# A change to a kernel

A Trainium2 kernel in raw Bass. Each change is traced through the code before it is run; then its result is given, and at the end why.

## The inputs

From the reference program:

~~~python
kernel_name = 'mk_gnn_preln_d2_gnn_r8_7d0ddf'
~~~

The reference program's inputs, by name, type and shape:

~~~text
x: float32 [1250, 1024]
src: int32 [41250]
dst: int32 [41250]
edge_type_2: int32 [41250]
L0_gnn_ln_weight: float32 [1024]
L0_gnn_W_rel: float32 [2, 1024, 286]
L0_gnn_W_root: float32 [1024, 286]
L0_gnn_conv_bias: float32 [286]
L0_gnn_wo_weight: float32 [286, 1024]
L1_gnn_W: float32 [1024, 1024]
L1_gnn_a: float32 [1, 2048]
~~~

## The kernel

This version passes the check below. Parts that the changes do not touch are left out, as marked.

~~~python
import math
import concourse.bass as bass
from concourse import mybir
from contextlib import ExitStack
def rgcn_gat_kernel(nc, x, src, dst, edge_type, ln_weight, w_rel, w_root, conv_bias, wo_weight, w_gat, a_gat, out):
    F32, R32, BF16, F16 = mybir.dt.float32, mybir.dt.float32r, mybir.dt.bfloat16, mybir.dt.float16
    I32, U16 = mybir.dt.int32, mybir.dt.uint16
    ALU, ACT, AX = mybir.AluOpType, mybir.ActivationFunctionType, mybir.AxisListType.X
    N, D = x.shape
    E = src.shape[0]
    RELS, _, F = w_rel.shape
    P = 128
    T = 125
    TILES = N // T
    KT = D // P
    CHUNKS = E // T
    CG = 3
    CP = CHUNKS // CG
    WD = 5
    PAIR = 2 * T
    WINDOWS = N // WD
    BLOCKS = RELS * TILES
    WC = BLOCKS * WD
    SLOTS = 2
    SRCS = 128
# ... lines 26 to 29 left out
    GW = 5
    NG = T // (GW * WD)
    GC = GW * WC
# ... lines 33 to 36 left out
    FT = 127
    FR = F - 2 * FT
# ... lines 39 to 41 left out
    FB = F + FH + 1
# ... lines 43 to 45 left out
    CB = T + 1
    ROUND = 12582912.0
    EPS_LN, EPS_T5, EPS_GAT, SLOPE = 1e-5, 1e-6, 1e-5, 0.1
# ... lines 49 to 51 left out
    def data(t):
        return t + 1 + CREDIT
    def room(t):
        return t + 1
# ... lines 56 to 59 left out
    def done(n):
        return n + 1 + NG
    def place_in_ring(n):
        return n % (RING + MORE) if n >= RING + FIRST else n
    def buffer_free(n):
# ... lines 65 to 70 stand in the diff
        return 2 * t + h + 1
    def pieces(t):
        return ((0, HALF), (HALF, D)) if t < TILES - 1 else ((0, HALF), (HALF, HALF + HALF // 2), (HALF + HALF // 2, D))
# ... lines 74 to 86 left out
    ctx = ExitStack()
    with ctx:
        def sem(name):
            return ctx.enter_context(nc.semaphore(name))
        def sb(scope, name, shape, dt):
            return scope.enter_context(nc.sbuf_tensor(name, shape, dt))
# ... lines 93 to 99 stand in the diff
        mv = [sb(ctx, f"mv{b}", [T, 2], F32) for b in range(2)]
        ssq = [sb(ctx, f"ssq{b}", [T, 1], F32) for b in range(2)]
        dot = [sb(ctx, f"dot{b}", [T, 2], F32) for b in range(2)]
        logits = sb(ctx, "logits", [T, 2, TILES], F32)
# ... lines 104 to 122 left out
        adj0 = sb(zero_adj_of, "adj0", [T, BLOCKS, T], R32)
# ... lines 124 to 126 left out
        def lay(at, *rows):
            tensors = []
            for name, shape, dt in rows:
                place[name] = at
                with ExitStack() as here:
                    if at:
                        sb(here, f"below_{name}", [P, at // 2], BF16)
                    tensors.append(sb(here, name, shape, dt))
                at += -(-math.prod(shape[1:]) * (2 if dt in (BF16, F16, U16) else 4) // 32) * 32
            return tensors, at
# ... lines 137 to 139 left out
        pairs_of = lambda name, shape, dt: [(f"{name}{b}", shape, dt) for b in range(2)]
        small, at = lay(0, ("iota", [P, 2 * SRCS], F16), ("wkey", [P, 2, SLOTS * WINDOWS], F16), ("xkey", [T, 2, CHUNKS], F32), ("xlist", [T, CHUNKS], F32),
                        ("xiota", [T, GC], F16), ("xoff", [T, TILES * NG], F32), ("xhot", [T, XHOT], BF16), ("table", [1, 1], I32), ("ones_p", [P, 2], F32), ("found", [P, 1], F32), ("bias_b", [T, F], F32), ("root", [T, TILES, F], F32))
        iota, wkey, xkey, xlist, xiota, xoff, xhot, table, ones_p, found, bias_b, root = small
        (sum_16,), end1 = lay(place["xkey"], ("sum_16", [T, TILES, T], F16))
        (yT_hi2, yT_lo2), end3 = lay(place["xlist"], ("yT_hi2", [FT, len(FK), T], R32), ("yT_lo2", [FT, 2, T], R32))
        assert end3 <= place["xhot"]
        (ident_16,), end2 = lay(place["xhot"], ("ident_16", [P, P], F16))
        assert end1 <= place["xlist"] and end2 <= place["table"]
        xt, at = lay(at, *pairs_of("xt", [T, D], F32))
        (w_hi, hT_hi0, hT_hi1, hT_lo0, hT_lo1, junk, lnw, lnw_rows), end1 = lay(
            at, ("w_hi", [P, KT, 2, FB], R32), *pairs_of("hT_hi", [P, KT, T], R32), *pairs_of("hT_lo", [P, KT, T], R32),
# ... lines 152 to 158 stand in the diff
        (msg_hi, msg_lo), at = lay(h_end, ("msg_hi", [T, TILES, RELS, FP], R32), ("msg_lo", [T, TILES, RELS, F], R32))
        assert at - 8 * D >= place["msg_lo"] + 4 * 6 * RELS * F
        ahead, _ = lay(at - 8 * D, ("xt2", [T, D], F32), ("xt3", [T, D], F32))
        xt_of = lambda t: ahead[t - 2] if 2 <= t < AHEAD else xt[t % 2]
        (win, kk, woff, wid, iw, below, pick, few), end1 = lay(
            at, ("win", [T, 2, SPAN], F32), ("kk", [P, 3, SLOTS * WINDOWS], F32), ("woff", [P, SLOTS * WINDOWS], F32), ("wid", [T, 2], F32),
            ("iw", [CP, WINDOWS], F32), ("below", [CP, CG, WINDOWS], BF16), ("pick", [CP, CG, WINDOWS], BF16), ("few", [T, 2, T], F32))
        (ring,), at = lay(at, ("ring", [P, RING, GW, HOT], BF16))
        assert end1 <= at
        (w_lo, ht0, ht1), _ = lay(at, ("w_lo", [P, KT, 2, FB], R32), *pairs_of("ht", [T, D], F32))
# ... lines 169 to 171 left out
        late = [(f"wg{k}", [P, 2, D], R32) for k in range(4, KT)]
        (a_b, gT_hi1, gT_lo1, wg4, wg5, wg6, wg7, al_b, wg0, wg1, wg2, wg3), at = lay(
            h_end, ("a_b", [T, 2, D], F32), ("gT_hi1", [P, KT, T], R32), ("gT_lo1", [P, KT, T], R32), *late, ("al_b", [T, N], F32),
            *[(f"wg{k}", [P, 2, D], R32) for k in range(4)])
        wg = [wg0, wg1, wg2, wg3, wg4, wg5, wg6, wg7]
# ... lines 177 to 185 stand in the diff
        att, att_hi, att_lo, xr, hp = atts[0:2], atts[2:4], atts[4:6], [xr0, xr1], [hp0, hp1]
        al_at = h_end + 8192 + 2 * 4000 + 4 * 8192
        assert end1 <= al_at
        (em0, em1, rinv0, rinv1, asum0, asum1, some), end1 = lay(
            al_at + 5024, *pairs_of("em", [T, D], F32), *pairs_of("rinv", [T, 1], F32), *pairs_of("asum", [T, T], F32),
# ... lines 191 to 193 left out
        em, rinv, asum = [em0, em1], [rinv0, rinv1], [asum0, asum1]
        assert end1 <= at
        EARLY = TILES - 2
        ps = ctx.enter_context(nc.psum_tensor("ps", [P, 8, 512], F32))
        bank = lambda n, p, c: ps[0:p, n, 0:c]
# ... lines 199 to 202 left out
        def hots(n):
            at = place_in_ring(n)
            return (ring_first[:, n - RING] if RING <= n < RING + FIRST else ring[:, at] if at < RING else ring_more[:, at - RING])
        def counts_bank(n):
            return ps[0:T, n % 2, 0:GC].rearrange("p (n r d) -> p r n d", n=GW, d=WD)
        def columns(adj, b, g):
            first = T * b + GW * WD * g
            return adj[:, :, first:first + GW * WD].rearrange("p r (n d) -> p r n d", d=WD)
# ... lines 211 to 221 stand in the diff
        S["wraw_in"] = [sem(f"wraw_in{k}") for k in range(KT)]
        S["wo_in"] = [sem(f"wo_in{n}") for n in range(len(FK))]
        S["wg_in"] = [sem(f"wg_in{k}") for k in range(KT)]
        block = ctx.enter_context(nc.Block())
# ... lines 226 to 239 left out
        def _(sp):
# ... lines 241 to 342 left out
            def store(t, b):
                for h, ends in enumerate(pieces(t)):
                    cut = slice(*ends)
                    sp.wait_ge(S["res_rdy"], half(t, h))
                    move(row(out, t)[:, cut], xr[b][:, cut], ("out_done", b))
            for b in range(2):
                sp.sem_inc(S["out_done"][b], 64)
# ... lines 350 to 358 left out
        def _(pool):
            G = nc.gpsimd
            pool.sem_inc(S["xh_rdy"], CREDIT)
            pool.sem_inc(S["asum_rdy"], CREDIT)
# ... lines 363 to 368 stand in the diff
            rounding = dict(allow_small_or_imprecise_dtypes=True)
            G.memset(ones[:], 1.0)
            G.iota(iota[:], [[1, SRCS], [0, SLOTS]], base=0, channel_multiplier=0, **rounding)
            def residual(t, b, d):
                pool.wait_ge(S["h1_rdy"], data(t))
                G.tensor_tensor(xt_of(t)[:], ht[b][:], xt_of(t)[:], ALU.add).then_inc(S["xh_rdy"], 1)
            def more_constants():
# ... lines 376 to 383 left out
                G.iota(woff[:], [[0, SLOTS], [-WC, WINDOWS]], base=0, **whole)
                G.iota(xiota[:], [[1, GC]], base=0, **whole)
                G.iota(xoff[:], [[-GC, TILES * NG]], base=0, **whole).then_inc(S["more_consts"], 1)
            def gather_windows():
                pool.wait_ge(S["span_rdy"], 1)
# ... lines 389 to 394 stand in the diff
            more_constants()
            pipeline((residual, 0), steps=(AHEAD, TILES - 2))
            gather_windows()
            pipeline((residual, 0), steps=(TILES - 2, TILES))
            def att_sum(t, b, d):
                whole = att0 if t == 0 else att[b]
                pool.wait_ge(S["att_p"], data(t))
                pool.wait_ge(S["r_ps"], room(t))
                pool.wait_ge(S["asum_rdy"], room1(t))
                G.tensor_tensor(some[:], whole[:, 0:5], whole[:, 5:10], ALU.add).then_inc(S["sum_step"], 1)
                pool.wait_ge(S["sum_step"], 3 * t + 1)
                G.tensor_tensor(some[:, 0:2], some[:, 0:2], some[:, 2:4], ALU.add).then_inc(S["sum_step"], 1)
                pool.wait_ge(S["sum_step"], 3 * t + 2)
                G.tensor_tensor(some[:, 0], some[:, 0], some[:, 1], ALU.add).then_inc(S["sum_step"], 1)
                pool.wait_ge(S["sum_step"], 3 * t + 3)
                G.tensor_tensor(asum[b][:], some[:, 0], some[:, 4], ALU.add).then_inc(S["asum_rdy"], 1)
            pipeline((att_sum, 0))
        @block.scalar
        def _(act):
            A = nc.scalar
# ... lines 415 to 418 left out
            act.sem_inc(S["win_out"], NG)
# ... lines 420 to 424 left out
            def deviation(t, b):
                act.wait_ge(S["var_rdy"], data(t))
                A.activation(stats1[:, bass.ds(t, 1), 2], mv[b][:, 1:2], ACT.Sqrt,
                             bias=eps[0:T, 0:1]).then_inc(S["sd_rdy"], 1)
# ... lines 429 to 434 left out
            def mean_square(t, b):
# ... lines 436 to 439 left out
                A.activation(stats1[:, bass.ds(t, 1), 5], ssq[b][:], ACT.Sqrt,
                             bias=eps[0:T, 1:2], scale=1.0 / D).then_inc(S["rm_rdy"], 1)
# ... lines 442 to 502 left out
            def counts_evicted(t, b, g, usual=False):
# ... lines 504 to 515 left out
                A.copy(columns(adj_hi, b, g), bank_of).then_inc(S["win_out"], 1)
                if usual:
                    act.wait_ge(S["win_out"], done(n))
                    whole = lambda adj: adj[:, :, T * b + GW * WD * g:T * b + GW * WD * (g + 1)]
                    A.copy(whole(adj_16), whole(adj_hi).bitcast(F32)).then_inc(S["win_16"], 1)
            def split_wo_of(n):
                    act.wait_ge(S["wo_in"][n], 32)
                    A.copy(wo_hi[:, n, :], wo_raw[:, n, :]).then_inc(S["wo_hi_rdy"], 1)
            def split_wo():
# ... lines 525 to 527 left out
                A.copy(wo_mix[:], wo_rest[:]).then_inc(S["wo_hi_rdy"], 1)
            def counts_out(t, b, d, parts=range(3)):
                for c in parts:
                    act.wait_ge(S["c_ps"], 3 * t + c + 1 + 3 * CREDIT)
                    n = min(4, TILES - 4 * c)
# ... lines 533 to 540 stand in the diff
                    act.wait_ge(S["o_ps"], room1(t))
                    to = yT_hi
                for n, (k, size) in enumerate(FK):
                    last = A.activation(to[0:size, n, :], ps[0:size, 5, n * T:(n + 1) * T], ACT.Copy, bias=-1.0)
                last.then_inc(S["yT_hi_rdy"], 1)
            act.sem_inc(S["c_used"], 2 * CREDIT)
            def load_wg(k):
                if k == 1:
                    act.wait_ge(S["sum_16"], data(TILES - 1))
                if k == 4:
                    act.wait_ge(S["s_ps"], data(TILES - 1))
                act.dma_start(wg_raw[k][:], w_gat[k * P:(k + 1) * P, :]).then_inc(S["wg_in"][k], 16)
            def split_gat_weights(ks):
                for k in ORDER[ks.start:ks.stop]:
                    act.wait_ge(S["wg_in"][k], 16)
                    A.copy(wg[k][:, 0], wg_raw[k][:]).then_inc(S["wg_hi_rdy"], 1)
# ... lines 557 to 559 left out
            def deviation2(t, b):
                act.wait_ge(S["mv2_rdy"], data(t))
                A.activation(stats2[:, bass.ds(t, 1), 0], mv[b][:, 1:2], ACT.Sqrt, bias=eps[0:T, 0:1]).then_inc(S["sd2_rdy"], 1)
            def norm2(t, b):
                act.wait_ge(S["rstd2_rdy"], data(t))
                A.activation(x1t[b][:], x1t[b][:], ACT.Relu, bias=stats2[:, bass.ds(t, 1), 1],
                             scale=stats2[:, bass.ds(t, 1), 0]).then_inc(S["g1_rdy"], 1)
            def transposed2(t, b, d):
                act.wait_ge(S["gT_ps"], data(t))
                act.wait_ge(S["h_ps"], room(t))
                for h in range(2):
# ... lines 571 to 577 stand in the diff
                    broadcast_out(t - 1, 1 - b, 2 + (1 - b))
            def broadcast_out(t, b, n):
                act.wait_ge(S["al_ps"], data(t))
                A.copy(al_b[:, bass.ds(t * T, T)], bank(n, T, T)).then_inc(S["al_rdy"], 1)
            def weighed(t, b, d):
                act.wait_ge(S["att_v"], data(t))
                A.activation(att[b][:], att[b][:], ACT.Exp, scale=-1.0).then_inc(S["att_e"], 1)
            def split_att(t, b, d):
                act.wait_ge(S["att_p"], data(t))
                act.wait_ge(S["p_ps"], half_room(t, 1))
                A.copy(att_hi[b][:], att[b][:]).then_inc(S["att_hi_rdy"], 1)
# ... lines 589 to 595 stand in the diff
            def second_layer():
                pipeline((normed2, 0), (lambda t, b, d: transposed2(t, b, d) if t >= 2 else None, 1), (projected, 2), steps=(2, TILES))
                transposed2(TILES - 1, 1, TILES // 2 - 1)
                back_to_exp()
                act.wait_ge(S["first_v"], 1)
                A.activation(att0[:, 0:EARLY], att0[:, 0:EARLY], ACT.Exp, scale=-1.0).then_inc(S["first_e"], 1)
                projected(TILES - 2, 0, TILES // 2 - 1)
                act.wait_ge(S["first_p"], 1)
                A.copy(att0_hi[:, 0:EARLY], att0[:, 0:EARLY]).then_inc(S["first_hi"], 1)
                projected(TILES - 1, 1, TILES // 2 - 1)
                act.wait_ge(S["att_v"], data(0))
                A.activation(att0[:, EARLY:TILES], att0[:, EARLY:TILES], ACT.Exp, scale=-1.0).then_inc(S["att_e"], 1)
                act.wait_ge(S["att_p"], data(0))
                A.copy(att0_hi[:, EARLY:TILES], att0[:, EARLY:TILES]).then_inc(S["att_hi_rdy"], 1)
                weighed(1, 1, 0)
                split_att(1, 1, 0)
                broadcast_out(TILES - 1, 1, 3)
                weighed(2, 0, 1)
                normalised(0, 0, 0)
                pipeline((weighed, 0), (split_att, 1), (normalised, 2), steps=(3, TILES + 1))
            with act.If_eq(flag, 0):
                act.wait_ge(S["g_ps"], data(TILES - 1))
                A.copy(ident_16[:], ident[:])
                act.sem_inc(S["win_out"], NG)
                act.sem_inc(S["win_16"], NG)
                tile = lambda t: (t, t % 2, t // 2)
                def evicted(t, *groups):
                    for g in groups:
                        counts_evicted(t, t % 2, g, True)
# ... lines 625 to 701 left out
        def _(dve):
            V = nc.vector
            dve.sem_inc(S["hot_used"], NG)
# ... lines 705 to 712 stand in the diff
            links = [0]
            def link(instruction):
                links[0] += 1
# ... lines 716 to 776 left out
                V.tensor_scalar(table[:], bank(6, 1, 1), -1.0, float(E), ALU.mult, ALU.add).then_inc(S["table_rdy"], 1)
# ... lines 778 to 787 left out
                dve.sem_inc(S["ticks"], 1)
# ... lines 789 to 832 left out
            def rows_of(n):
                to = hots(n)
# ... lines 835 to 857 left out
            split_weights(range(2, KT))
            mean_square(0)
            variance(2, 0)
# ... lines 861 to 867 stand in the diff
            moments(4, 0, 2)
            messages(1, 1, 0)
# ... lines 870 to 900 left out
            dve.sem_inc(S["sum_16"], CREDIT)
            def summed(t, b, d):
                mine = slice(T * b, T * (b + 1))
                dve.wait_ge(S["win_16"], done(nth(t, NG - 1)))
                dve.wait_ge(S["c_ps"], 3 * room1(t))
                V.tensor_tensor(sum_16[:], adj_16[:, 0:TILES, mine], adj_16[:, TILES:BLOCKS, mine], ALU.add).then_inc(S["sum_16"], 1)
            def split_wo():
                for n in range(2):
                    dve.wait_ge(S["wo_hi_rdy"], n + 1)
                    V.tensor_tensor(wo_lo[:, n, :], wo_raw[:, n, :], wo_hi[:, n, :].bitcast(F32),
                                    ALU.subtract).then_inc(S["wo_split"], 1)
                dve.wait_ge(S["wo_hi_rdy"], 3)
                middle = slice(FR, 2 * FR)
                V.tensor_tensor(wo_mix[middle, :], wo_rest[middle, :], wo_mix[middle, :].bitcast(F32), ALU.subtract).then_inc(S["wo_split"], 1)
            def z_of(t, b, d):
                dve.wait_ge(S["s_ps"], data(t))
                V.tensor_scalar(deg[:, 0], ps[0:T, 2:4, F], 1.0, None, ALU.max).then_inc(S["deg_rdy"], 1)
                dve.wait_ge(S["deg_rdy"], data(t))
                V.reciprocal(deg[:, 1], deg[:, 0]).then_inc(S["inv_rdy"], 1)
                dve.wait_ge(S["inv_rdy"], data(t))
# ... lines 921 to 934 stand in the diff
                    V.scalar_tensor_tensor(low[:, n, :], ps[0:FT, 5, n * T:(n + 1) * T], -1.0,
                                           high[:, n, :].bitcast(F32), ALU.add, ALU.subtract)
                lower = slice(2 * FR, 3 * FR)
                last = V.scalar_tensor_tensor(high[lower, 2, :], ps[lower, 5, 2 * T:3 * T], -1.0,
                                              high[lower, 2, :].bitcast(F32), ALU.add, ALU.subtract)
                last.then_inc(S["yT_lo_rdy"], 1)
            def output1(t, b, d):
                dve.wait_ge(S["o_ps"], data(t))
                dve.wait_ge(S["xb_in"][b], came(t, b))
                V.tensor_tensor(xt[b][:].rearrange("p (h n) -> p h n", h=2), ps[0:T, 6:8, :],
                                xt[b][:].rearrange("p (h n) -> p h n", h=2), ALU.add).then_inc(S["x1_rdy"], 1)
# ... lines 946 to 952 left out
                V.tensor_tensor(xt[b][:, cut], ps[0:T, 6 + h, :], xt[b][:, cut], ALU.add).then_inc(S["x1_rdy" if h else "x1_half"], 1)
# ... lines 954 to 960 left out
            def variance2(t, b):
                dve.wait_ge(S["mv2_rdy"], room1(t))
                dve.wait_ge(S["x1_in"][b], came(t, b))
                bn_tile(x1t[b], t, "bn2_rdy")
                dve.wait_ge(S["bn2_rdy"], data(t))
                dve.sem_inc(S["ticks"], 1)
                V.bn_aggr(mv[b][:], bn[:]).then_inc(S["mv2_rdy"], 1)
            def deviation2(t, b):
                dve.wait_ge(S["sd2_rdy"], data(t))
                V.reciprocal(stats2[:, bass.ds(t, 1), 0], stats2[:, bass.ds(t, 1), 0]).then_inc(S["rs2_rdy"], 1)
                dve.wait_ge(S["rs2_rdy"], data(t))
                V.scalar_tensor_tensor(stats2[:, bass.ds(t, 1), 1], mv[b][:, 0:1], -1.0,
                                       stats2[:, bass.ds(t, 1), 0], ALU.mult, ALU.mult).then_inc(S["rstd2_rdy"], 1)
            def transposed2(t, b, d):
# ... lines 975 to 978 left out
                last.then_inc(S["gT_lo_rdy"], 1)
# ... lines 980 to 982 left out
            def dots(t, b):
                dve.wait_ge(S["h_ps"], data(t))
# ... lines 985 to 996 stand in the diff
                hps = ps[0:T, 4 + 2 * b:6 + 2 * b, :]
                dve.wait_ge(S["h_act"], data(t))
                V.tensor_tensor(low, hps,
                                h_hi[:, bass.ds(t, 1), :].bitcast(F32).rearrange("p o (h n) -> p (o h) n", h=2), ALU.subtract).then_inc(S["h_dve"], 1)
            def first_scores(lo, hi, u, n, v):
                V.tensor_tensor(att0[:, lo:hi], al_b[:, 0:T].unsqueeze(1).broadcast_to([T, hi - lo, T]),
                                logits[:, 1, lo:hi].unsqueeze(2).broadcast_to([T, hi - lo, T]), ALU.add).then_inc(S[u], 1)
                dve.wait_ge(S[u], n)
                V.scalar_tensor_tensor(att0[:, lo:hi], att0[:, lo:hi], SLOPE, att0[:, lo:hi], ALU.mult, ALU.max).then_inc(S[v], 1)
            def first_weights(lo, hi, e, n, p):
                dve.wait_ge(S[e], n)
                V.scalar_tensor_tensor(att0[:, lo:hi], att0[:, lo:hi], FINITE, counts[:, lo:hi, 0:T], ALU.min, ALU.mult).then_inc(S[p], 1)
            def first_low(lo, hi, split, m):
                dve.wait_ge(S[split], m)
                return V.tensor_tensor(att0_lo[:, lo:hi], att0[:, lo:hi], att0_hi[:, lo:hi].bitcast(F32), ALU.subtract)
            def added(t, b):
                if t >= 3:
                    dve.wait_ge(S["att_lo_rdy"], room(t))
                    dve.wait_ge(S["asum_rdy"], room(t))
                dve.wait_ge(S["al_rdy"], data(t))
                V.tensor_tensor(att[b][:], al_b[:, bass.ds(t * T, T)].unsqueeze(1).broadcast_to([T, TILES, T]),
                                logits[:, 1, :].unsqueeze(2).broadcast_to([T, TILES, T]), ALU.add).then_inc(S["att_u"], 1)
            def sloped(t, b):
                dve.wait_ge(S["att_u"], data(t))
                V.scalar_tensor_tensor(att[b][:], att[b][:], SLOPE, att[b][:], ALU.mult, ALU.max).then_inc(S["att_v"], 1)
            def counted_in(t, b):
                dve.wait_ge(S["att_e"], data(t))
                V.scalar_tensor_tensor(att[b][:], att[b][:], FINITE, counts[:, :, bass.ds(t * T, T)], ALU.min, ALU.mult).then_inc(S["att_p"], 1)
            def low_part(t, b):
                dve.wait_ge(S["att_hi_rdy"], data(t))
                V.tensor_tensor(att_lo[b][:], att[b][:], att_hi[b][:].bitcast(F32), ALU.subtract).then_inc(S["att_lo_rdy"], 1)
            def scores(t, b, d):
                added(t, b)
                sloped(t, b)
            def weights(t, b, d):
                counted_in(t, b)
# ... lines 1033 to 1039 stand in the diff
                for h, ends in enumerate(pieces(t)):
                    cut = slice(*ends)
                    dve.wait_ge(S["p_ps"], half(t, h))
                    V.tensor_scalar(hp[b][:, cut], heads(b, h, ends), rinv[b][:, 0:1], 0.0, ALU.mult, ALU.max).then_inc(S["m_rdy"], 1)
                    dve.wait_ge(S["m_rdy"], half(t, h))
                    dve.wait_ge(S["xr_in"][b], came(t, b))
                    V.scalar_tensor_tensor(xr[b][:, cut], hp[b][:, cut], -1.0, xr[b][:, cut], ALU.add, ALU.add).then_inc(S["rr_rdy"], 1)
                    dve.wait_ge(S["rr_rdy"], half(t, h))
                    dve.wait_ge(S["el_rdy"], half(t, h))
                    V.scalar_tensor_tensor(xr[b][:, cut], em[b][:, cut], 1.0, xr[b][:, cut], ALU.min, ALU.add).then_inc(S["res_rdy"], 1)
            def second_layer():
# ... lines 1051 to 1055 left out
                dve.wait_ge(S["logit_rdy"], data(TILES - 3))
# ... lines 1057 to 1060 left out
                first_low(0, EARLY, "first_hi", 1).then_inc(S["first_lo"], 1)
                dots(TILES - 1, 1)
                dve.wait_ge(S["logit_rdy"], data(TILES - 1))
# ... lines 1064 to 1068 left out
                first_low(EARLY, TILES, "att_hi_rdy", data(0)).then_inc(S["att_lo_rdy"], 1)
# ... lines 1070 to 1075 left out
            with dve.If_eq(flag, 0):
                tile = lambda t: (t, t % 2, t // 2)
                def rows(t, *groups):
# ... lines 1079 to 1085 stand in the diff
                y_of(*tile(0))
                summed(*tile(1))
                split_wo()
# ... lines 1089 to 1128 left out
                dve.sem_inc(S["hot_used"], TILES * NG)
# ... lines 1130 to 1138 left out
                dve.sem_inc(S["sum_16"], TILES)
# ... lines 1140 to 1152 left out
        def _(pe):
            M = nc.tensor
            for n in ("hT_ps", "g_ps", "s_ps", "yT_ps", "o_ps", "gT_ps", "h_ps", "al_ps", "r_ps"):
                pe.sem_inc(S[n], CREDIT)
            pe.sem_inc(S["p_ps"], 2 * CREDIT)
            pe.sem_inc(S["c_ps"], 3 * CREDIT)
# ... lines 1159 to 1172 left out
            def windows_transposed():
                pe.wait_ge(S["win_in"], 32)
                for j in range(SLOTS):
                    for h in range(2):
                        at = j * WINDOWS + h * T
# ... lines 1178 to 1196 left out
            def products_of(t, k):
# ... lines 1198 to 1200 left out
                to, hi, lo = [bank(2 + 2 * t + n, T, FB) for n in range(2)], hT_hi[t][:, k, :], hT_lo[t][:, k, :]
# ... lines 1202 to 1263 left out
            last_products()
            pe.wait_ge(S["table_rdy"], 1)
            flag = beyond_flag(pe)
# ... lines 1267 to 1273 stand in the diff
                n = nth(t, g)
                pe.wait_ge(S["win_out"], bank_free(n))
                pe.wait_ge(S["win_lo"], bank_free(n))
                to, srcs, wide = ps[0:T, (NG * b + g) % 2, 0:GC], xhot[:, GC:GC + T], xhot[:, 0:GC]
                pe.wait_ge(S["x_ready"], n * CHUNKS + 1)
                M.matmul(to, srcs, wide, start=True, stop=False, skip_group_check=True).then_inc(S["x_used"], 1)
                with pe.Fori(1, CHUNKS) as k:
                    pe.wait_ge(S["x_ready"], n * CHUNKS + k + 1)
                    M.matmul(to, srcs, wide, start=False, stop=True, skip_group_check=True).then_inc(S["x_used"], 1)
            def rest_too(first, *groups):
                pe.wait_ge(S["win_lo"], first)
                for to, lhsT, rhs in groups:
                    M.matmul(to, lhsT, rhs, start=False, stop=True, skip_group_check=True)
            def summed(r, more=False, some=range(TILES)):
                def relation(t, b, d):
# ... lines 1289 to 1295 stand in the diff
                        pe.wait_ge(S["zz_rdy"], room1(t))
                    for s in some:
                        if not more and t == 0 and r == 0 and s == TILES - 1:
# ... lines 1299 to 1308 left out
                    if r == RELS - 1 and some[-1] == TILES - 1:
                        last.then_inc(S["s_ps"], 1)
                return relation
            def counts_transposed(more, parts=range(3)):
                def tile(t, b, d):
                    mine = slice(T * b, T * (b + 1))
                    for c in parts:
# ... lines 1316 to 1322 stand in the diff
                        else:
                            pe.wait_ge(S["yT_lo_rdy"], room1(t))
# ... lines 1325 to 1335 stand in the diff
                            for r in range(RELS):
                                if r == RELS - 1 and s == some[-1]:
                                    rest_too(done(nth(t, NG - 1)), *[(to[v], adj_lo[:, q * TILES + v, mine], ident_r[0:T, 0:CB])
                                                                    for v in some for q in range(RELS)])
                                last = M.matmul(to[s], adj_hi[:, r * TILES + s, mine], ident_r[0:T, 0:CB], start=(s == some[0] and r == 0),
                                                stop=(r == RELS - 1), skip_group_check=True)
                        last.then_inc(S["c_ps"], 1)
                return tile
            def y_transposed(t, b, d):
                pe.wait_ge(S["y_rdy"], data(t))
# ... lines 1346 to 1352 stand in the diff
                    if h == 0:
                        pe.wait_ge(S["yT_lo_rdy"], data(t))
                        pe.wait_ge(S["wo_split"], len(FK))
                    if halves and h == 0 and t == TILES - 1:
                        pe.wait_ge(S["x1_half"], 1)
                    elif h == 0 or halves and t == TILES - 1:
                        pe.wait_ge(S["x1_rdy"], room1(t))
                    cut = slice(HALF * h, HALF * (h + 1))
                    to = ps[0:T, 6 + h, :]
# ... lines 1362 to 1378 left out
            def products2(t, b, d):
                pe.wait_ge(S["gT_lo_rdy"], data(t))
                pe.wait_ge(S["h_dve"], room(t))
                if t < 2:
                    pe.wait_ge(S["x1_rdy"], data(TILES - 2 + t))
                for n, k in enumerate(ORDER):
                    if t == 0:
                        pe.wait_ge(S["wg_rdy"], n + 1)
                    for h in range(2):
                        cut = slice(HALF * h, HALF * (h + 1))
                        to, hi, lo = ps[0:T, 4 + 2 * b + h, :], gT_hi[b][:, k, :], gT_lo[b][:, k, :]
                        M.matmul(to, hi, wg[k][:, 0, cut], start=n == 0, stop=False)
                        M.matmul(to, hi, wg[k][:, 1, cut], start=False, stop=False)
                        last = M.matmul(to, lo, wg[k][:, 0, cut], start=False, stop=n == KT - 1)
                last.then_inc(S["h_ps"], 1)
# ... lines 1394 to 1406 stand in the diff
                M.matmul(to, hi[:, s, :], h_hi[:, s, cut], start=s == 0, stop=False)
                M.matmul(to, hi[:, s, :], h_lo[:, s, cut], start=False, stop=False)
                return M.matmul(to, lo[:, s, :], h_hi[:, s, cut], start=False, stop=s == TILES - 1)
            def gathered(t, b, d):
                if t == 0:
                    return
                pe.wait_ge(S["att_lo_rdy"], data(t))
                for h, ends in enumerate(pieces(t)):
# ... lines 1415 to 1417 left out
                    last.then_inc(S["p_ps"], 1)
                    if h == 0:
                        row_sum(t, b)
            def second_layer():
                pipeline((lambda t, b, d: transposed2(t, b, d) if t >= 2 else None, 1), (products2, 2))
                pe.wait_ge(S["h_dve"], data(TILES - 2))
                pe.wait_ge(S["first_lo"], 1)
# ... lines 1425 to 1436 left out
            with pe.If_eq(flag, 0):
                pe.sem_inc(S["hot_used"], NG)
# ... lines 1439 to 1441 left out
                half = TILES // 2
# ... lines 1443 to 1514 left out
~~~

## The check

Each version is built for the chip and then run in the instruction-level simulator with its race detector on. The run must end, and the outputs must be finite and agree with the reference within bounds. A version can fail by a data race, a semaphore race, a deadlock, NaN or inf, wrong values, a read of memory that it has not written, or a refusal by the build. The simulator fills memory that was never written with NaN and refuses most reads of bytes that still belong to an earlier tile.

## Change 1, to the kernel above

~~~diff
--- before.py
+++ after.py
@@ -65,6 +65,8 @@
         return done(n - RING - MORE)
     def bank_free(n):
         return done(n - 2)
+    def dots_done(t):
+        return 2 * t + 2
     def half(t, h):
         return 2 * t + h + 1 + 2 * CREDIT
     def half_room(t, h):
@@ -93,7 +95,7 @@
         ident = sb(ctx, "ident", [P, P], F32)
         ident_r = sb(ctx, "ident_r", [P, P], R32)
         ones = sb(ctx, "ones", [T, TILES * RELS], F32)
-        eps = sb(ctx, "eps", [P, 2], F32)
+        eps = sb(ctx, "eps", [P, 3], F32)
         stats1 = sb(ctx, "stats1", [T, TILES, 6], F32)
         stats2 = sb(ctx, "stats2", [T, TILES, 2], F32)
         bn = sb(ctx, "bn", [T, 2, 6], F32)
@@ -152,7 +154,7 @@
             ("junk", [T, D], BF16), ("lnw", [P, KT], F32), ("lnw_rows", [KT, P], F32))
         hT_hi, hT_lo = [hT_hi0, hT_hi1], [hT_lo0, hT_lo1]
         (wo_hi, wo_lo, wo_mix, wo_rest, yb, zb, eb, deg, yT_hi, yT_lo, adj_hi), end2 = lay(
-            at, ("wo_hi", [FT, 2, D], R32), ("wo_lo", [FT, 2, D], R32), ("wo_mix", [3 * FR, D], R32), ("wo_rest", [3 * FR, D], F32), ("yb", [T, F + 2 * FR], F32), ("zb", [T, F], F32), ("eb", [T, F], F32),
+            at, ("wo_hi", [FT, 2, D], R32), ("wo_lo", [FT, 2, D], R32), ("wo_mix", [3 * FR, D], R32), ("wo_rest", [3 * FR, D], F32), ("yb", [T, F], F32), ("zb", [T, F], F32), ("eb", [T, F], F32),
             ("deg", [T, 2, RELS], F32), ("yT_hi", [FT, len(FK), T], R32), ("yT_lo", [FT, 2, T], R32), ("adj_hi", [T, BLOCKS, PAIR], R32))
         (h_hi, h_lo), h_end = lay(0, ("h_hi", [T, TILES, D], R32), ("h_lo", [T, TILES, D], R32))
         assert end1 <= h_end and end2 <= h_end
@@ -177,9 +179,9 @@
         assert at >= lo_end and at >= end2
         (att0, att0_hi, att0_lo), end1 = lay(at, ("first_att", [T, TILES, T], F32), ("first_att_hi", [T, TILES, T], R32),
                                              ("first_att_lo", [T, TILES, T], R32))
-        (x1t0, x1t1, gT_hi0, gT_lo0, diag0, diag1), _ = lay(
-            at, *pairs_of("x1t", [T, D], F32), ("gT_hi0", [P, KT, T], R32), ("gT_lo0", [P, KT, T], R32), *pairs_of("diag", [T, T], F32))
-        x1t, gT_hi, gT_lo, diag = [x1t0, x1t1], [gT_hi0, gT_hi1], [gT_lo0, gT_lo1], [diag0, diag1]
+        (x1t0, x1t1, gT_hi0, gT_lo0), _ = lay(
+            at, *pairs_of("x1t", [T, D], F32), ("gT_hi0", [P, KT, T], R32), ("gT_lo0", [P, KT, T], R32))
+        x1t, gT_hi, gT_lo = [x1t0, x1t1], [gT_hi0, gT_hi1], [gT_lo0, gT_lo1]
         (*atts, xr0, xr1, hp0, hp1), end1 = lay(
             h_end, *pairs_of("att", [T, TILES, T], F32), *pairs_of("att_hi", [T, TILES, T], R32), *pairs_of("att_lo", [T, TILES, T], R32),
             *pairs_of("xr", [T, D], F32), *pairs_of("hp", [T, D], F32))
@@ -211,11 +213,11 @@
         names = """edges_in lnw_in lnw_ps w_split h1_rdy bias_in g_ps wo_split xh_rdy x1_rdy o_ps wg_rdy a_in gT_ps h_dve
             res_rdy zeros consts more_consts sd_rdy ssq_rdy rm_rdy hT_hi_rdy g_act win_out c_used e_rdy yT_hi_rdy
             g1_rdy gT_hi_rdy h_act att_e att_hi_rdy m_rdy asum_rdy sum_step el_rdy r_ps msgpad var_rdy rstd_rdy hT_ps wraw_hi rms_rdy
-            table_rdy x_used hot_used s_ps c_ps wo_hi_rdy z_rdy yT_ps rs2_rdy sd2_rdy wg_hi_rdy rstd2_rdy h_ps
+            table_rdy x_used hot_used s_ps c_ps wo_hi_rdy yT_ps rs2_rdy sd2_rdy wg_hi_rdy rstd2_rdy h_ps
             al_ps al_rdy att_v att_p p_ps rinv_rdy bn_rdy rs_rdy hT_lo_rdy g_dve win_lo deg_rdy inv_rdy
             z1_rdy zz_rdy y_rdy yT_lo_rdy bn2_rdy mv2_rdy gT_lo_rdy att_u att_lo_rdy den_rdy rr_rdy dchain
             last_in list_rdy list_out spans_out xlist_in picks_rdy rows_rdy span_rdy win_in wkeyp_rdy found_rdy total_rdy win_16 sum_16 zero_used zero_out x1_half o_half hot_ready x_ready dot_rdy
-            half_hT half_hi half_lo diag_rdy logit_rdy first_u first_v first_e first_p first_hi first_lo""".split() + ["ticks"]
+            bias_rdy half_hT half_hi half_lo logit_rdy first_u first_v first_e first_p first_hi first_lo sum_rdy""".split() + ["ticks"]
         S = {n: sem(n) for n in names}
         for n in ("x_in", "x_ahead", "xh_out", "xh_ahead", "xb_in", "x1_in", "xr_in", "x1_out", "out_done"):
             S[n] = [sem(f"{n}{b}") for b in range(2)]
@@ -363,6 +365,7 @@
             G.memset(ident[:], 0.0).then_inc(S["zeros"], 1)
             G.memset(eps[:, 0:1], EPS_LN)
             G.memset(eps[:, 1:2], EPS_T5)
+            G.memset(eps[:, 2:3], -1.0)
             pool.wait_ge(S["zeros"], 1)
             G.affine_select(out=ident[:], in_=ident[:], compare_op=ALU.not_equal, fill=1.0, base=0,
                             pattern=[[-1, P]], channel_multiplier=1).then_inc(S["consts"], 1)
@@ -389,6 +392,8 @@
                 pool.wait_ge(S["spans_out"], 16)
                 for h in range(2):
                     G.indirect_dma_start(win[:, h, :], None, spans_dram[:], bass.IndirectOffsetOnAxis(span_of[:, h:h + 1], 0)).then_inc(S["win_in"], 16)
+            pool.wait_ge(S["bias_in"], 16)
+            G.tensor_scalar(bias_b[:], bias_b[:], 1.0, None, ALU.add).then_inc(S["bias_rdy"], 1)
             pool.wait_ge(S["w_split"], KT - 1)
             for t in range(AHEAD):
                 residual(t, t % 2, t // 2)
@@ -533,8 +538,8 @@
                     A.copy(counts[:, bass.ds(t, 1), 4 * T * c:4 * T * c + n * T].rearrange("p o (n s) -> p (o n) s", s=T),
                            ps[0:T, 4 + c % 2, 0:n * CB].rearrange("p (n s) -> p n s", s=CB)[:, :, 0:T]).then_inc(S["c_used"], 1)
             def elu(t, b, d):
-                act.wait_ge(S["z_rdy"], data(t))
-                A.activation(eb[:], eb[:], ACT.Exp).then_inc(S["e_rdy"], 1)
+                act.wait_ge(S["zz_rdy"], data(t))
+                A.activation(eb[:], zb[:], ACT.Exp, bias=eps[0:T, 2:3]).then_inc(S["e_rdy"], 1)
             def y_split(t, b, d, to=None):
                 act.wait_ge(S["yT_ps"], data(t))
                 if to is None:
@@ -571,7 +576,7 @@
                     last = A.copy(gT_hi[b][:, 4 * h:4 * h + 4, :], tp_bank(h))
                 last.then_inc(S["gT_hi_rdy"], 1)
             def projected(t, b, d):
-                act.wait_ge(S["diag_rdy"], data(t))
+                act.wait_ge(S["dot_rdy"], dots_done(t))
                 A.copy(h_hi[:, bass.ds(t, 1), :].rearrange("p o (h n) -> p (o h) n", h=2),
                        ps[0:T, 4 + 2 * b:6 + 2 * b, :]).then_inc(S["h_act"], 1)
                 if not (t == 0):
@@ -589,7 +594,10 @@
             def normalised(t, b, d):
                 act.wait_ge(S["rinv_rdy"], data(t))
                 for h, (first, end) in enumerate(pieces(t)):
-                    act.wait_ge(S["m_rdy"], half(t, h))
+                    if t == TILES - 1:
+                        act.wait_ge(S["p_ps"], half(t, h))
+                    else:
+                        act.wait_ge(S["m_rdy"], half(t, h))
                     act.wait_ge(S["res_rdy"], half_room(t, min(h, 1)))
                     A.activation(em[b][:, first:end], heads(b, h, (first, end)), ACT.Exp,
                                  scale=rinv[b][:, 0:1]).then_inc(S["el_rdy"], 1)
@@ -705,8 +713,8 @@
             dve.sem_inc(S["win_lo"], NG)
             dve.sem_inc(S["x_used"], 1)
             for n in ("bn_rdy", "var_rdy", "rs_rdy", "rstd_rdy", "rms_rdy", "hT_lo_rdy", "g_dve", "deg_rdy", "inv_rdy", "z1_rdy",
-                      "zz_rdy", "z_rdy", "y_rdy", "yT_lo_rdy", "x1_rdy", "bn2_rdy", "mv2_rdy", "rs2_rdy", "rstd2_rdy", "gT_lo_rdy", "h_dve",
-                      "att_u", "att_v", "att_p", "att_lo_rdy", "den_rdy", "rinv_rdy", "logit_rdy", "diag_rdy"):
+                      "zz_rdy", "y_rdy", "yT_lo_rdy", "x1_rdy", "bn2_rdy", "mv2_rdy", "rs2_rdy", "rstd2_rdy", "gT_lo_rdy", "h_dve",
+                      "att_u", "att_v", "att_p", "att_lo_rdy", "den_rdy", "rinv_rdy", "logit_rdy"):
                 dve.sem_inc(S[n], CREDIT)
             for n in ("m_rdy", "rr_rdy", "res_rdy"):
                 dve.sem_inc(S[n], 2 * CREDIT)
@@ -861,7 +869,7 @@
             mean_square(1)
             deviation(2, 0)
             moments(3, 1, 1)
-            dve.wait_ge(S["bias_in"], 16)
+            dve.wait_ge(S["bias_rdy"], 1)
             messages(0, 0, 0)
             low_parts(2, 0)
             mean_square(2)
@@ -921,14 +929,9 @@
                 V.scalar_tensor_tensor(zb[:], bank(2, T, F), deg[:, 1, 0:1], root[:, bass.ds(t, 1), :], ALU.mult, ALU.add).then_inc(S["z1_rdy"], 1)
                 dve.wait_ge(S["z1_rdy"], data(t))
                 V.scalar_tensor_tensor(zb[:], bank(3, T, F), deg[:, 1, 1:2], zb[:], ALU.mult, ALU.add).then_inc(S["zz_rdy"], 1)
-                dve.wait_ge(S["zz_rdy"], data(t))
-                V.tensor_scalar(eb[:], zb[:], 0.0, None, ALU.min).then_inc(S["z_rdy"], 1)
             def y_of(t, b, d):
                 dve.wait_ge(S["e_rdy"], data(t))
-                V.scalar_tensor_tensor(yb[:, 0:F], zb[:], 0.0, eb[:], ALU.max, ALU.add)
-                again = lambda ap: ap[:, 2 * FT:F].unsqueeze(1).broadcast_to([T, 2, FR])
-                V.scalar_tensor_tensor(yb[:, F:F + 2 * FR].rearrange("p (j f) -> p j f", j=2), again(zb), 0.0, again(eb),
-                                       ALU.max, ALU.add).then_inc(S["y_rdy"], 1)
+                V.scalar_tensor_tensor(yb[:], eb[:], 1.0, zb[:], ALU.min, ALU.max).then_inc(S["y_rdy"], 1)
             def y_split(t, b, d, high=yT_hi, low=yT_lo):
                 dve.wait_ge(S["yT_hi_rdy"], data(t))
                 for n in range(2):
@@ -985,12 +988,11 @@
                 dve.wait_ge(S["a_in"], 32)
                 halves = lambda ap: ap.rearrange("p (h n) -> p h n", h=2)
                 hps = ps[0:T, 4 + 2 * b:6 + 2 * b, :]
+                dve.wait_ge(S["al_ps"], room(t))
                 for s in range(2):
                     V.tensor_tensor_reduce(out=halves(h_lo[:, TILES - 1, :]), in0=hps, in1=halves(a_b[:, s, :]), scale=1.0, scalar=0.0,
                                                   op0=ALU.mult, op1=ALU.add, accum_out=dot[b][:, s:s + 1]).then_inc(S["dot_rdy"], 1)
                     dve.wait_ge(S["dot_rdy"], 2 * t + s + 1)
-                dve.wait_ge(S["al_ps"], room(t))
-                V.tensor_scalar(diag[b][:], ident[0:T, 0:T], dot[b][:, 0:1], None, ALU.mult).then_inc(S["diag_rdy"], 1)
                 V.tensor_copy(logits[:, :, bass.ds(t, 1)], dot[b][:].unsqueeze(2)).then_inc(S["logit_rdy"], 1)
             def projected_low(t, b):
                 low = h_lo[:, bass.ds(t, 1), :].rearrange("p o (h n) -> p (o h) n", h=2)
@@ -1033,7 +1035,9 @@
                 low_part(t, b)
             def result(t, b, d):
                 dve.wait_ge(S["r_ps"], data(t))
-                V.tensor_scalar(rinv[b][:], ps[0:T, b, 0:1], EPS_GAT, None, ALU.add).then_inc(S["den_rdy"], 1)
+                V.tensor_reduce(rinv[b][:], ps[0:T, b, 0:T], AX, ALU.add).then_inc(S["sum_rdy"], 1)
+                dve.wait_ge(S["sum_rdy"], t + 1)
+                V.tensor_scalar(rinv[b][:], rinv[b][:], EPS_GAT, None, ALU.add).then_inc(S["den_rdy"], 1)
                 dve.wait_ge(S["den_rdy"], data(t))
                 V.reciprocal(rinv[b][:], rinv[b][:]).then_inc(S["rinv_rdy"], 1)
                 dve.wait_ge(S["rinv_rdy"], data(t))
@@ -1079,7 +1083,9 @@
                     if t < TILES:
                         for g in groups:
                             rows_of(nth(t, g))
-                dve.sem_inc(S["sum_16"], 1)
+                dve.wait_ge(S["zero_out"], NG)
+                both = adj0[:].bitcast(F32)
+                V.tensor_tensor(sum_16[:], both[:, 0:TILES], both[:, TILES:BLOCKS], ALU.add).then_inc(S["sum_16"], 1)
                 rows(2, 0, 1, 2, 3)
                 z_of(*tile(0))
                 rows(2, 4)
@@ -1267,7 +1273,10 @@
             def counted(t, *groups):
                 for g in groups:
                     n = nth(t, g)
-                    pe.wait_ge(S["win_out"], bank_free(n))
+                    if n < NG + 2:
+                        pe.wait_ge(S["zero_out"], n - 1)
+                    else:
+                        pe.wait_ge(S["win_out"], bank_free(n))
                     pe.wait_ge(S["hot_ready"], n + 1)
                     windows_counted(n).then_inc(S["hot_used"], 1)
             def all_counted(t, b, g):
@@ -1289,7 +1298,10 @@
                     mine = slice(T * b, T * (b + 1))
                     counts_in = done(nth(t, NG - 1))
                     if r == 0:
-                        pe.wait_ge(S["win_out"], counts_in)
+                        if more or t > 0:
+                            pe.wait_ge(S["win_out"], counts_in)
+                        else:
+                            pe.wait_ge(S["zero_out"], NG)
                         pe.wait_ge(S["z1_rdy"], room1(t))
                         pe.wait_ge(S["g_dve"], data(TILES - 1 if more else TILES - 2))
                     else:
@@ -1316,7 +1328,7 @@
                         if c == 0:
                             if more:
                                 pe.wait_ge(S["win_out"], done(nth(t, NG - 1)))
-                            elif t > 0:
+                            else:
                                 pe.wait_ge(S["sum_16"], data(t))
                         if c != 1:
                             pe.wait_ge(S["c_used"], 3 * t + c // 2 + 3 * CREDIT)
@@ -1325,11 +1337,6 @@
                         some = range(4 * c, min(4 * c + 4, TILES))
                         to = {s: ps[0:T, 4 + c % 2, (s % 4) * CB:(s % 4 + 1) * CB] for s in some}
                         for s in some:
-                            if not more and t == 0:
-                                for r in range(RELS):
-                                    last = M.matmul(to[s], adj0[:, r * TILES + s, :], ident_r[0:T, 0:CB], start=(s == some[0] and r == 0),
-                                                    stop=(r == RELS - 1), skip_group_check=True)
-                                continue
                             if not more:
                                 last = M.matmul(to[s], sum_16[:, s, :], ident_16[0:T, 0:CB], start=s == some[0], stop=True, skip_group_check=True)
                                 continue
@@ -1346,7 +1353,7 @@
                 pe.wait_ge(S["c_used"], 3 * t + 2 + 3 * CREDIT)
                 for n in range(2):
                     M.transpose(ps[0:FT, 5, n * T:(n + 1) * T], yb[:, n * FT:(n + 1) * FT], ident[0:T, 0:T])
-                last = M.transpose(ps[0:3 * FR, 5, 2 * T:3 * T], yb[:, 2 * FT:F + 2 * FR], ident[0:T, 0:T])
+                last = M.transpose(ps[0:3 * FR, 5, 2 * T:3 * T], yb[:, 2 * FT:F].unsqueeze(1).broadcast_to([T, 3, FR]), ident[0:T, 0:T])
                 last.then_inc(S["yT_ps"], 1)
             def output1(h, halves=False):
                 def part(t, b, d):
@@ -1394,13 +1401,13 @@
                 if t > 0:
                     broadcast(t - 1, 1 - b, 2 + (1 - b))
             def broadcast(t, b, n):
-                pe.wait_ge(S["diag_rdy"], data(t))
+                pe.wait_ge(S["dot_rdy"], dots_done(t))
                 pe.wait_ge(S["al_rdy"], room(t))
-                M.matmul(bank(n, T, T), ones[:, 0:1].broadcast_to([T, T]), diag[b][:], start=True, stop=True).then_inc(S["al_ps"], 1)
+                M.transpose(bank(n, T, T), dot[b][:, 0:1].broadcast_to([T, T]), ident[0:T, 0:T]).then_inc(S["al_ps"], 1)
             def row_sum(t, b):
                 pe.wait_ge(S["asum_rdy"], data(t))
                 pe.wait_ge(S["rinv_rdy"], room(t))
-                M.matmul(ps[0:T, b, 0:2], asum[b][:], ones[:, 0:2], start=True, stop=True).then_inc(S["r_ps"], 1)
+                M.transpose(ps[0:T, b, 0:T], asum[b][:], ident[0:T, 0:T]).then_inc(S["r_ps"], 1)
             def weighted(b, hi, lo, s, h, ends):
                 cut = slice(*ends)
                 to = heads(b, h, ends)
~~~

### Trace

1. Hunks in order.
- `dots_done(t) = 2t+2`.
- `eps` becomes [P,3]; Pool writes column 2 as -1.0.
- `yb` shrinks to [T,F]; `diag` goes.
- Semaphores `z_rdy`, `diag_rdy` go; `bias_rdy`, `sum_rdy` come.
- Pool adds 1.0 to `bias_b` after `bias_in`.
- ACT `elu` reads `zb` with bias `eps[0:T,2:3]` and waits on `zz_rdy`.
- ACT `projected` waits on `dot_rdy`.
- ACT `normalised`, last tile, waits on `p_ps` instead of `m_rdy`.
- DVE waits on `bias_rdy` before `messages(0,0,0)`.
- `z_of` loses its min; `y_of` becomes one instruction.
- `dots`: the `al_ps` wait moves up, the `diag` write goes.
- `result` reduces `ps[0:T,b,0:T]`.
- DVE forms `sum_16` of tile 0 from `adj0` after `zero_out`.
- PE `counted`, `summed`, `counts_transposed` change waits; the tile 0 matmuls on `adj0` in `counts_transposed` go.
- PE `y_transposed`, `broadcast`, `row_sum` become transposes, two with broadcast operands.

2. ELU algebra. Before: `yb = max(z,0) + exp(min(z,0))`, which is elu(z)+1, and `y_split` takes the 1 off with `bias=-1.0`. After: `zb = z+1`, `eb = exp(zb-1) = exp(z)`, `yb = max(min(eb,1), z+1)`. For z = 2: max(1,3) = 3. For z = -1: max(0.368,0) = 0.368. Since exp(z) ≥ 1+z, the identity holds for every z ≤ 0. `eb` now takes an unclamped exponent; it overflows only for z near 88, which the printed lines give no cause to expect. That `bias_b` enters `root` once lies in `messages`, left out.

3. `bias_b`. The DMA raises `bias_in` to 16, Pool waits, adds, raises `bias_rdy`; DVE waits for 1. The operand is SBUF fp32, legal on Pool. The DMA's issue point is left out. `eps[:,2:3]` is written before the `affine_select` that raises `consts`; ACT's wait on it is left out.

4. `eb` and `zb` reuse. `elu(t)` waits `zz_rdy >= data(t)`, raised by the second write of `zb`. `z_of(t+1)` overwrites `zb`: is ACT's read finished? With a single `zb`, `y_of(t)` has to precede `z_of(t+1)`, and it waits `e_rdy >= data(t)`, raised on the activation's completion. `elu(t+1)` overwrites `eb` after `zz_rdy(t+1)`, raised by a DVE instruction queued behind `y_of(t)`; the Trainium skill (PSUM — Partial Sum Buffer) gives that queue as strict FIFO, and three semaphore waits in `z_of` lie between. Both hazards are covered.

5. `dot_rdy`. It has no credit: `dots` waits `2*t+s+1`, so tile 0 ends at 2, tile 3 at 8. `lay` splits `TILES` by `c` in 4s over three parts and `att_sum` adds 5+5 rows, so TILES = 10 and tile 9 ends at 20 = `dots_done(9)`. ACT reads banks `4+2b:6+2b` after both reduces complete; `projected_low` follows `h_act`. PE reads `dot[b]` after `dots_done(t)`. `dots(t+2)` overwrites `dot[b]` only after `al_ps >= room(t+2) = t+3`; `done`-style credit gives `data(t) = t+1+CREDIT`, which with CREDIT = 2 (room two tiles back, two buffers) equals t+3. The moved wait covers PE's read.

6. Transposes. `dot[b][:,0:1].broadcast_to([T,T])` transposed gives out[i,j] = dot[j], as ones·diag did. `row_sum` writes out[i,j] = asum[j,i]; the free-axis reduce gives the same sum over j. All are fp32 into one bank, 125 columns. `row_sum(t+2)` waits `rinv_rdy >= room`, which follows the reduce through `sum_rdy` and `den_rdy`. `sum_rdy` counts t+1, one increment per `result`. The y transpose takes a [T,3,FR] pattern with step 0 for 3·FR output partitions, giving three copies of columns 254..F as before. Whether the builder accepts a three-dimensional or step-0 transpose operand, the Trainium skill does not say; a refusal is possible but not shown.

7. `sum_16` for tile 0. DVE waits `zero_out >= NG`, NG = 125/25 = 5, then reads `adj0`, writes F16 counts, raises `sum_16` to `data(0)`; PE waits for it at c == 0. `sum_16` lies over `xkey` onward, `ident_16` over `xhot`. ACT writes `ident_16` at the start of its branch with no increment of its own. PE formerly first read it at t = 1, after `sum_16(1)` and so `win_16`, raised by later ACT copies. It now reads it at t = 0. Ordering then needs a later ACT increment in the chain: `zero_out`, whose writer is left out, or `c_used`. Open. `summed(1)` waits `c_ps >= 3*room1(1)` before overwriting `sum_16`, which covers PE's new read.

8. `counted` and `summed`. `done(n) = n+6`. For n = 5, 6 the wait becomes `zero_out >= 4, 5`, the eviction of groups 3 and 4 of tile 0 from banks 1 and 0. For n = 7, `bank_free(7) = done(5) = 11`: ACT's two `sem_inc(win_out, NG)` give 10 and the first eviction 11. The counts agree; the increments of `zero_out` are left out.

9. `normalised` on the last tile. `pieces(9)` has three pieces: (0,512), (512,768), (768,1024) for D = 1024 (KT = 8, from `wg0..wg7`). With CREDIT = 2, `half(9,h)` = 23, 24, 25. PE raises `p_ps` once per piece. DVE `result`:
`dve.wait_ge(S["p_ps"], half(t, h))`
`V.tensor_scalar(hp[b][:, cut], heads(b, h, ends), ...).then_inc(S["m_rdy"], 1)`
ACT now:
`act.wait_ge(S["p_ps"], half(t, h))`
`A.activation(em[b][:, first:end], heads(b, h, (first, end)), ...)`
Both read the same expression `heads(b, h, ends)`, the matmul output `to` of `weighted`, hence PSUM, partitions 0..124. Does another wait order the two reads?

10. Piece 0, t = 9. ACT waits `rinv_rdy >= data(9)`: raised by the reciprocal, which precedes DVE's read, and DVE waits on that same value just before it. ACT waits `res_rdy >= half_room(9,0)`, a value of an earlier tile. DVE waits on `el_rdy` only before its third instruction, after its PSUM read. `row_sum` follows piece 0 on PE, so `p_ps >= 23` is long met when `rinv_rdy` rises. Both engines are released by the same increment and read the same bank. `m_rdy` was the only edge from DVE's read to ACT's, and it is gone for this tile.

11. Pieces 1 and 2. ACT waits `p_ps >= 24, 25` and an earlier tile's `res_rdy`; its reads of these pieces are equally free against DVE's. The Trainium skill (PSUM — Partial Sum Buffer) states that any two engines on one bank and quadrant at once raise a collision error, a ScalarE read against a VectorE read included, and that colliding readers mostly get wrong data. No line closes this.

12. Weighing. Steps 2 to 6 and 8 close on printed waits and counts. A build refusal of the broadcast transposes would come first but rests on unknown builder behaviour. The `ident_16` read of step 7 is possible only. The missing edge of steps 9 to 11 is shown by printed lines and holds on every schedule that reaches tile 9. The forecast is a PSUM bank conflict between ACT and DVE in `normalised`/`result` on the last tile.

Verdict before the run: it fails with a data race (chance of passing: 14 in 100).

### Result

The version was refused by the build.

~~~text
AssertionError: matmul: the stationary operand (lhsT) lowers to [[286, 125], [0, 3], [1, 32]], which must be a [K, M] pattern with exactly one free dimension (got 3 dims including the partition dim); slice or rearrange lhsT so its free dims merge (the compiler back end: "RHS AP can only have one free dimension")
  line 1520, in kernel: rgcn_gat_kernel(nc, *args)
  line 1158, in rgcn_gat_kernel: @block.tensor
  line 1467, in _: y_transposed(*tile(0))
  line 1356, in y_transposed: last = M.transpose(ps[0:3 * FR, 5, 2 * T:3 * T], yb[:, 2 * FT:F].unsqueeze(1).broadcast_to([T, 3, FR]), ident[0:T, 0:T])
~~~

## Trying a fix

Step 6 of the trace left open whether the builder takes this operand. The message answers: `[286, 125]` is the partition dimension of `yb`, now F = 286 columns wide, and `[0, 3]`, `[1, 32]` are the three repeats and FR = 32 columns. They cannot merge, so the copies must again stand contiguously in `yb`.

~~~diff
--- before.py
+++ after.py
@@ -155,5 +155,5 @@
         hT_hi, hT_lo = [hT_hi0, hT_hi1], [hT_lo0, hT_lo1]
         (wo_hi, wo_lo, wo_mix, wo_rest, yb, zb, eb, deg, yT_hi, yT_lo, adj_hi), end2 = lay(
-            at, ("wo_hi", [FT, 2, D], R32), ("wo_lo", [FT, 2, D], R32), ("wo_mix", [3 * FR, D], R32), ("wo_rest", [3 * FR, D], F32), ("yb", [T, F], F32), ("zb", [T, F], F32), ("eb", [T, F], F32),
+            at, ("wo_hi", [FT, 2, D], R32), ("wo_lo", [FT, 2, D], R32), ("wo_mix", [3 * FR, D], R32), ("wo_rest", [3 * FR, D], F32), ("yb", [T, F + 2 * FR], F32), ("zb", [T, F], F32), ("eb", [T, F], F32),
             ("deg", [T, 2, RELS], F32), ("yT_hi", [FT, len(FK), T], R32), ("yT_lo", [FT, 2, T], R32), ("adj_hi", [T, BLOCKS, PAIR], R32))
         (h_hi, h_lo), h_end = lay(0, ("h_hi", [T, TILES, D], R32), ("h_lo", [T, TILES, D], R32))
@@ -932,5 +932,8 @@
             def y_of(t, b, d):
                 dve.wait_ge(S["e_rdy"], data(t))
-                V.scalar_tensor_tensor(yb[:], eb[:], 1.0, zb[:], ALU.min, ALU.max).then_inc(S["y_rdy"], 1)
+                V.scalar_tensor_tensor(yb[:, 0:F], eb[:], 1.0, zb[:], ALU.min, ALU.max)
+                again = lambda ap: ap[:, 2 * FT:F].unsqueeze(1).broadcast_to([T, 2, FR])
+                V.scalar_tensor_tensor(yb[:, F:F + 2 * FR].rearrange("p (j f) -> p j f", j=2), again(eb), 1.0, again(zb),
+                                       ALU.min, ALU.max).then_inc(S["y_rdy"], 1)
             def y_split(t, b, d, high=yT_hi, low=yT_lo):
                 dve.wait_ge(S["yT_hi_rdy"], data(t))
@@ -1354,5 +1357,5 @@
                 for n in range(2):
                     M.transpose(ps[0:FT, 5, n * T:(n + 1) * T], yb[:, n * FT:(n + 1) * FT], ident[0:T, 0:T])
-                last = M.transpose(ps[0:3 * FR, 5, 2 * T:3 * T], yb[:, 2 * FT:F].unsqueeze(1).broadcast_to([T, 3, FR]), ident[0:T, 0:T])
+                last = M.transpose(ps[0:3 * FR, 5, 2 * T:3 * T], yb[:, 2 * FT:F + 2 * FR], ident[0:T, 0:T])
                 last.then_inc(S["yT_ps"], 1)
             def output1(h, halves=False):
~~~

The operand becomes one run of 3 * FR = 96 columns, and the new ELU form fills all of them before `y_rdy` rises. The width of `yb` and its space are those of the passing kernel. The other broadcast operand, `dot[b][:, 0:1]`, has one free dimension. Two risks remain that the refusal hid: the earlier read of `ident_16`, and ACT and DVE both reading one bank on the last tile, if the check objects to two reads. Chance of passing: 72 in 100.

The patched version failed with a data race.

~~~text
RaceCondition: Single-core race (core 0)
READ(ident_16) without proper synchronization with prior op WRITE(ident_16) which is Activation instruction #90, but this READ is only synchronized with Activation instructions through #89.
Prior Instruction I-740 : ACT TensorCopy wait:S[g_ps]>=12 out=[dt.float16@ident_16_set:[[128, 128], [1, 128]]] in=[dt.float32@ident_set:[[128, 128], [1, 128]]] 
Current Instruction I-4923 :  PE Matmult wait:S[c_used]>=6 out=[dt.float32@ps_set+2048:[[4096, 125], [1, 126]]] in=[dt.float16@ident_16_set:[[128, 125], [1, 126]], dt.float16@sum_16_set:[[1250, 125], [1, 125]]] start_tensor_calc=True stop_tensor_calc=True tile_size=(128, 128) tile_position=(0, 0) 
~~~

### A second try, on top of the first

The refusal is gone; a race that it hid shows, the one that step 7 left open. ACT instruction #90, `A.copy(ident_16[:], ident[:])`, raises no semaphore. PE's matmul into `ps_set+2048`, bank 4, with `c_used` >= 6 is t = 0, c = 0: its waits reach ACT only through #89. The change sent tile 0 down the `sum_16` path and dropped the `adj0` matmuls of `counts_transposed`, so `ident_16` is read before any later ACT increment covers it. `sum_16` comes from DVE after `zero_out`, which does not cover the copy. The copy gets its own completion count, waited for once; waiting on a later eviction could deadlock. The same slip, a dropped edge, stands in `normalised`: by the Trainium skill (PSUM — Partial Sum Buffer) ACT and DVE reading one bank collide, so `m_rdy` returns there.

~~~diff
--- before.py
+++ after.py
@@ -218,5 +218,5 @@
             z1_rdy zz_rdy y_rdy yT_lo_rdy bn2_rdy mv2_rdy gT_lo_rdy att_u att_lo_rdy den_rdy rr_rdy dchain
             last_in list_rdy list_out spans_out xlist_in picks_rdy rows_rdy span_rdy win_in wkeyp_rdy found_rdy total_rdy win_16 sum_16 zero_used zero_out x1_half o_half hot_ready x_ready dot_rdy
-            bias_rdy half_hT half_hi half_lo logit_rdy first_u first_v first_e first_p first_hi first_lo sum_rdy""".split() + ["ticks"]
+            bias_rdy half_hT half_hi half_lo logit_rdy first_u first_v first_e first_p first_hi first_lo sum_rdy ident_rdy""".split() + ["ticks"]
         S = {n: sem(n) for n in names}
         for n in ("x_in", "x_ahead", "xh_out", "xh_ahead", "xb_in", "x1_in", "xr_in", "x1_out", "out_done"):
@@ -595,8 +595,5 @@
                 act.wait_ge(S["rinv_rdy"], data(t))
                 for h, (first, end) in enumerate(pieces(t)):
-                    if t == TILES - 1:
-                        act.wait_ge(S["p_ps"], half(t, h))
-                    else:
-                        act.wait_ge(S["m_rdy"], half(t, h))
+                    act.wait_ge(S["m_rdy"], half(t, h))
                     act.wait_ge(S["res_rdy"], half_room(t, min(h, 1)))
                     A.activation(em[b][:, first:end], heads(b, h, (first, end)), ACT.Exp,
@@ -624,5 +621,5 @@
             with act.If_eq(flag, 0):
                 act.wait_ge(S["g_ps"], data(TILES - 1))
-                A.copy(ident_16[:], ident[:])
+                A.copy(ident_16[:], ident[:]).then_inc(S["ident_rdy"], 1)
                 act.sem_inc(S["win_out"], NG)
                 act.sem_inc(S["win_16"], NG)
@@ -1333,4 +1330,6 @@
                                 pe.wait_ge(S["win_out"], done(nth(t, NG - 1)))
                             else:
+                                if t == 0:
+                                    pe.wait_ge(S["ident_rdy"], 1)
                                 pe.wait_ge(S["sum_16"], data(t))
                         if c != 1:
~~~

The increment fires when the copy ends, and PE waits for it before its first read, so every read of `ident_16` follows the write. The copy itself waits only for `g_ps` >= 12, which `last_products` likely raises before the flag, so no cycle is seen. The restored `m_rdy` wait is that of the passing kernel. Risks are one semaphore more, and a later race, such as in the wider `row_sum` output, that this one hid. Chance of passing: 77 in 100.

The patched version passed the check.

The run confirms that the refusal and the `ident_16` race are gone; the patched version was not run on a chip. The wide `yb` and the `ident_rdy` wait cure those two faults. Given up are the narrow `yb`, the one-instruction `y_of` and, on the last tile, ACT's start on `p_ps` beside DVE. The `m_rdy` line was not tested alone. That a wait on a later eviction could deadlock is a guess at left-out lines, and so is what the second try says of `last_products`; the run shows only that no deadlock arose. The "must" of the first try is too strong: the message asks for one free dimension and does not itself call for copies in `yb`.

## Why change 1 failed

The rule that decides the first fault comes from the message: lhsT must be a [K, M] pattern with exactly one free dimension. Merging the two dimensions would need an outer step of 32, not 0. Before the change the three copies were real data: `yb` was `[T, F + 2 * FR]`, 350 columns, and `y_of` wrote columns 254..285 twice more behind F.

The rule of the second fault: with no drain or barrier between, a read on one engine is ordered after a compute write on another only through an increment raised by the write or by a later instruction that its engine itself executes, reached by waits. A sequencer-only `sem_inc`, such as the two of ACT right behind the copy, shows that the copy was dispatched, not that it ended. Before the change the tile 0 matmuls took `adj0` and `ident_r`. PE first read `ident_16` at t = 1, behind `sum_16`, which DVE raised after `win_16`, an increment of ACT copies queued behind the write.

On a chip. The build refuses this version, so no program exists and nothing reaches a chip.

The trace in hindsight. Step 6 reached the line of the refusal and left it as possible. Step 12 then ranked it below the bank conflict, and counted step 6 among the steps that close. The printed code gave the sign: the passing kernel spent an extra DVE instruction and `2 * FR` columns of `yb` so that this transpose read one contiguous run.

Step 6 also lumped two things together: step 0 is not the fault, since the kernel before the change passed with `ones[:, 0:1].broadcast_to([T, T])` as a stationary operand, and `dot[b][:, 0:1].broadcast_to([T, T])` likewise has one free dimension. Step 4 counts three waits in `z_of` where four are printed (`s_ps`, `deg_rdy`, `inv_rdy`, `z1_rdy`), and step 5 credits `lay` with the split of `TILES` in fours, which stands in `counts_out` and `counts_transposed`. Step 1 says that `y_transposed` becomes a transpose; it was three transposes before, and only the operand of the last changed. None of these slips touches the result.

Step 7 was right to call the `ident_16` read open: the first try's run showed it as a race. The bank conflict of steps 9 to 11 was neither confirmed nor refuted, since that run stopped at the race and the patched version no longer has the two free reads. The value CREDIT = 2, inferred in step 5, is borne out by the race message: `c_used` at 6 is 3 * CREDIT, and `g_ps` at 12 is TILES + CREDIT.

To carry over. When a change replaces copied columns by `unsqueeze(...).broadcast_to(...)` on a stationary operand of the PE, write out its [step, count] pairs: it must come to exactly one free dimension. The data operand of a PE transpose is such an operand. A step-0 dimension over a run longer than one element does not merge, and a refusal at build comes before any race. When a change moves the first read of a buffer earlier, find the increment that orders it after the write.
